# A change to a kernel

A Trainium2 kernel in raw Bass. Each change is traced through the code before it is run; then its result is given, and at the end why.

## The inputs

The reference program's inputs, by name, type and shape:

~~~text
x: float32 [16, 1024, 256]
adj: float32 [16, 1024, 1024]
L0_gnn_W1: float32 [5, 256, 512]
L0_gnn_b1: float32 [5, 512]
L0_gnn_W2: float32 [5, 512, 256]
L0_gnn_b2: float32 [5, 256]
L0_gnn_fusion_w: float32 [5]
L1_gnn_W: float32 [256, 256]
L1_gnn_bW: float32 [256]
L1_gnn_wai: float32 [1, 256]
L1_gnn_bai: float32 [1]
L1_gnn_waj: float32 [1, 256]
L1_gnn_baj: float32 [1]
L2_gnn_eps: float32 [1]
L2_gnn_W1: float32 [256, 512]
L2_gnn_b1: float32 [512]
L2_gnn_W2: float32 [512, 256]
L2_gnn_b2: float32 [256]
L3_gnn_epsilon: float32 []
L3_gnn_W1: float32 [256, 1024]
L3_gnn_b1: float32 [1024]
L3_gnn_rms_weight: float32 [1024]
L3_gnn_W2: float32 [1024, 256]
L3_gnn_b2: float32 [256]
~~~

## The kernel

This version passes the check below. Parts that the changes do not touch are left out, as marked.

~~~python
from contextlib import ExitStack
import concourse.bass as bass
from concourse import mybir
F32 = mybir.dt.float32
F32R = mybir.dt.float32r
ALU = mybir.AluOpType
ACT = mybir.ActivationFunctionType
AX = mybir.AxisListType
P = 128
GRAPHS, NODES, D = 16, 1024, 256
NT = NODES // P
DT = D // P
HALF = 512
QUARTER = 256
NQ = NODES // QUARTER
HID2, HID3 = 512, 1024
HT2, HT3 = HID2 // P, HID3 // P
LN_EPS, RMS_EPS = 1e-5, 1e-6
SLOPE = 0.2
MASKED, SINK = -9.0e15, -1.0e9
L0_NODES, L0_HID = 25, 512
GROUP_RUNS = [[(0, 25)], [(0, 9)], [(0, 1), (9, 6)], [(6, 3), (12, 3)], [(3, 3), (9, 3)]]
NG = len(GROUP_RUNS)
PAD = 32
PER = P // PAD
T0 = GRAPHS // PER
def group_size(g):
    return sum(n for _, n in GROUP_RUNS[g])
def row(ap):
    return ap.rearrange("(a n) -> a n", a=1)
def adj_resnorm(nc, x, adj, L0_W1, L0_b1, L0_W2, L0_b2, L0_fusion_w, W, bW, wai, bai, waj, baj,
                eps2, L2_W1, L2_b1, L2_W2, L2_b2, eps3, L3_W1, L3_b1, rms_w, L3_W2, L3_b2, out):
    x_l0 = nc.dram_tensor("x_after_l0", (GRAPHS, L0_NODES, D), F32, kind="Internal").ap()
    with ExitStack() as ctx:
        def sb(name, shape, dt=F32, c=ctx):
            return c.enter_context(nc.sbuf_tensor(name, shape, dt))
        def sem(name):
            return ctx.enter_context(nc.semaphore(name))
# ... lines 39 to 56 left out
        banks = [ctx.enter_context(nc.psum_tensor(f"bank{i}", [P, HALF], F32)) for i in range(8)]
# ... lines 58 to 65 left out
def prologue(nc, ctx, sem, banks, ident, ones, WT_hi, WT_lo, W12_hi, W12_lo, W13_hi, W13_lo,
# ... lines 67 to 70 left out
    ROWS = T0 * P
    KH = L0_HID // P
    with ExitStack() as pro:
        def sb(name, shape, dt=F32):
            return pro.enter_context(nc.sbuf_tensor(name, shape, dt))
# ... lines 76 to 95 left out
        AT = sb("AT", [P, NG, T0, P])
        XaT = [sb(f"XaT{g}", [P, DT, GRAPHS * group_size(g)]) for g in range(NG)]
        H1 = sb("H1", [P, 2, KH, T0 * PER, PAD])
        Z = sb("Z", [P, 2, T0, D])
# ... lines 100 to 121 left out
        with nc.Block() as block:
            @block.sync
            def _(sp):
                sp.wait_ge(s_zero, 2)
                for b in range(GRAPHS):
                    t, i = b // PER, b % PER
                    rows = slice(PAD * i, PAD * i + L0_NODES)
                    sp.dma_start(A0[rows, 0, b, 0:L0_NODES],
                                 adj[b, 0:L0_NODES, 0:L0_NODES]).then_inc(s_aload, 16)
                    sp.dma_start(X0[rows, t, :], x[b, 0:L0_NODES, :]).then_inc(s_aload, 16)
                sp.dma_start(G1[:], L0_W1.rearrange("g (t p) n -> p g t n", p=P)).then_inc(s_gload, 16)
                sp.dma_start(G2[:], L0_W2.rearrange("g (t p) n -> p g t n", p=P)).then_inc(s_gload, 16)
                sp.dma_start(W12_f[:], L2_W1.rearrange("(t p) n -> p t n", p=P)).then_inc(s_wload, 16)
                sp.dma_start(W13_f[:], L3_W1.rearrange("(t p) n -> p t n", p=P)).then_inc(s_wload, 16)
                sp.dma_start(W22[:], L2_W2.rearrange("(t p) n -> p t n", p=P)).then_inc(s_wload, 16)
                sp.dma_start(W23[:], L3_W2.rearrange("(t p) n -> p t n", p=P)).then_inc(s_wload, 16)
                sp.wait_ge(s_acc, NG * T0)
                for b in range(GRAPHS):
                    t, i = b // PER, b % PER
                    rows = slice(PAD * i, PAD * i + L0_NODES)
                    sp.dma_start(x_l0[b], X0[rows, t, :]).then_inc(s_store, 16)
                sp.wait_ge(s_store, 16 * GRAPHS)
                sp.wait_ge(s_wload, 16 * w_loads)
            @block.scalar
            def _(act):
                act.dma_start(W_nat[:], W.rearrange("(t p) n -> p t n", p=P)).then_inc(s_wload, 16)
                def column(dst, src):
                    act.dma_start(dst, src).then_inc(s_cload, 16)
# ... lines 150 to 219 left out
                def step(ins):
                    steps[0] += 1
                    ins.then_inc(s_dve, 1)
                    dve.wait_ge(s_dve, steps[0])
# ... lines 224 to 261 left out
                def bank():
                    dve.wait_ge(s_mm, n[0] + 1)
                    n[0] += 1
                    return banks[(n[0] - 1) % 6]
# ... lines 266 to 302 left out
            def _(pe):
                n = [0]
                def bank():
                    if n[0] >= 6:
                        pe.wait_ge(s_ev, n[0] - 5)
                    n[0] += 1
                    return banks[(n[0] - 1) % 6]
# ... lines 310 to 362 left out
                def hidden(g, h):
                    size = GRAPHS * group_size(g)
                    pe.wait_ge(s_ev, 4 + NG + DT * (g + 1))
                    for m in range(KH):
                        if h >= 2:
                            pe.wait_ge(s_hev, h - 1)
                        for d in range(DT):
                            last = nc.tensor.matmul(banks[6 + h % 2][:, 0:size], G1[:, g, d, m * P:(m + 1) * P],
                                                    XaT[g][:, d, :], start=(d == 0), stop=(d == DT - 1))
                        last.then_inc(s_hmm, 1)
                        h += 1
                    return h
                h = hidden(0, h)
                for g in range(NG):
# ... lines 377 to 386 left out
                    for t in range(T0):
                        dst = bank()
                        nc.tensor.matmul(dst[:, 0:D], AT[:, g, t, :], Z[:, g % 2, t, :],
                                         start=True, stop=True).then_inc(s_mm, 1)
def layers(nc, sb, sem, banks, ident, ones, WT_hi, WT_lo, W12_hi, W12_lo, W13_hi, W13_lo,
           W22, W23, b12, b13, rms_col, bW_row, b22_row, b23_row, v_rows, c_cols,
           cI2_hi, cI2_lo, cI3, neg_half, x, adj, x_l0, out):
    att = sb("att", [P, NT, NODES])
# ... lines 395 to 403 left out
    neg_mask = sb("neg_mask", [P, NODES])
    x_raw = sb("x_raw", [P, 2, D])
    prod = sb("prod", [P, D])
    bias_tmp = sb("bias_tmp", [P, D])
# ... lines 408 to 423 left out
    out_bank = [banks[6], banks[7]]
    s_att_in = [sem(f"adj_rows_loaded{t}") for t in range(NT)]
    s_col_in = [sem(f"adj_cols_loaded{i}") for i in range(2)]
    s_x_in = [sem(f"x_loaded{t}") for t in range(NT)]
    s_raw_in = [sem(f"x_raw_loaded{i}") for i in range(2)]
    s_stored = [sem(f"out_stored{t}") for t in range(NT)]
    s_turned = [sem(f"turn_bank_written{i}") for i in range(2)]
    s_turn_hi = [sem(f"turn_bank_hi_taken{i}") for i in range(2)]
    s_turn_free = [sem(f"turn_bank_lo_taken{i}") for i in range(2)]
    s_agg = [None] + [sem(f"agg_steps_l{n}") for n in (1, 2, 3)]
    s_agg_h0 = sem("agg_first_half")
    s_a_hi, s_a_lo = sem("a_hi_ready"), sem("a_lo_ready")
    s_hid_mm, s_hid_act = sem("hidden_bank_written"), sem("hidden_bank_read")
    s_sq_sum, s_rms = sem("squares_added"), sem("rms_factor")
    s_scaled, s_silu = sem("hidden_scaled"), sem("hidden_silu")
    s_out_mm, s_out_read = sem("out_bank_written"), sem("out_bank_read")
    s_var, s_rstd, s_y = sem("variance"), sem("rstd"), sem("normed")
    s_x_hi, s_x_lo, s_bias = sem("x_hi"), sem("x_lo"), sem("bias_added")
    s_diag = sem("diagonal_added")
    s_raw_used, s_var0, s_rstd0 = sem("x_raw_used"), sem("variance0"), sem("rstd0")
    s_aj, s_masked = sem("aj_columns"), sem("scores_masked")
    s_top, s_exp, s_sink_arg, s_sink, s_den = sem("row_tops"), sem("exps"), sem("sink_arg"), sem("sink"), sem("denominators")
    s_dve = sem("vector_steps")
    LN = NT
    TURNS = 2 * NT + 1 + NQ
    TURN_AJ, TURN_RMS = NT + 1, 2 * NT + 1
    AGG = NT - 1
    HID = NQ * (HT2 + HT3)
    STEPS_FIRST = 3 * NT + 5 + 2 * NT + 2
    STEPS = STEPS_FIRST + 3 * 2 * NT
    def steps_by(k):
        return min(k + 1, AGG)
    def adj_use(k):
        return NT + k + (1 if k >= 1 else 0)
    def turn(b, last, u):
        return 1 + b * TURNS + u - (1 if last and u > TURN_AJ else 0)
    def split_count(b, last, u):
        return 1 + b * TURN_RMS + u - (1 if last and u > TURN_AJ else 0)
    with nc.Block() as block:
        @block.sync
        def _(sp):
            def load_x(dst, b, t, done):
                if t == 0:
                    sp.dma_start(dst[0:L0_NODES], x_l0[b]).then_inc(done, 16)
                    sp.dma_start(dst[L0_NODES:P], x[b, L0_NODES:P, :]).then_inc(done, 16)
                else:
                    sp.dma_start(dst, x[b, t * P:(t + 1) * P, :]).then_inc(done, 16)
            def load_raw(b, prior=True):
                for t in range(NT):
                    if t >= 2:
                        sp.wait_ge(s_raw_used, b * NT + t - 1)
                    elif prior:
                        sp.wait_ge(s_raw_used, b * NT)
                    load_x(x_raw[:, t % 2, :], b, t, s_raw_in[t % 2])
            def load_rows(b):
                for t in range(NT):
                    sp.dma_start(att[:, t, :], adj[b, t * P:(t + 1) * P, :]).then_inc(s_att_in[t], 16)
            def load_col(b, k):
                sp.dma_start(adj_col[:, k % 2], adj[b, :, k * P:(k + 1) * P].rearrange("(t p) m -> p t m", p=P))\
                  .then_inc(s_col_in[k % 2], 16)
            def graph(b, last):
                load_col(b, 0)
                load_col(b, 1)
                if not last:
                    load_raw(b + 1)
                    sp.wait_ge(s_turned[1], turn(b, last, NT))
                    load_rows(b + 1)
                for k in range(2, NT):
                    sp.wait_ge(s_turned[1], turn(b, last, adj_use(k - 2) + 1))
                    load_col(b, k)
                for t in range(NT):
                    sp.wait_ge(s_y, b * 4 * LN + 3 * LN + t + 1)
                    sp.dma_start(out[b, t * P:(t + 1) * P, :], x_res[:, t, :]).then_inc(s_stored[t], 16)
                    if t >= 2 and not last:
                        next_x(b, t - 2)
                if not last:
                    next_x(b, NT - 2)
                    next_x(b, NT - 1)
            def next_x(b, t):
                sp.wait_ge(s_stored[t], (b + 1) * 16)
                load_x(x_res[:, t, :], b + 1, t, s_x_in[t])
            load_raw(0, prior=False)
            load_rows(0)
            for t in range(NT):
                load_x(x_res[:, t, :], 0, t, s_x_in[t])
            with sp.Fori(0, GRAPHS - 1) as b:
                graph(b, False)
            graph(GRAPHS - 1, True)
            for t in range(NT):
                sp.wait_ge(s_stored[t], GRAPHS * 16)
        @block.tensor
        def _(pe):
            def turn_begin(i, b, last, u):
                if i == 0:
                    pe.wait_ge(s_turn_free[0], turn(b, last, u))
                else:
                    pe.wait_ge(s_turn_free[1], split_count(b, last, min(u, TURN_RMS)))
                    if u > TURN_RMS:
                        pe.wait_ge(s_scaled, b * NQ * HT3 + (u - TURN_RMS) * HT3)
            def turn_att(b, last, k):
                for i in range(2):
                    turn_begin(i, b, last, k)
                    for j in range(4):
                        mm = nc.tensor.transpose(turn_bank[i][:, j * P:(j + 1) * P],
                                                 att[:, 4 * i + j, k * P:(k + 1) * P], ident[:])
                    mm.then_inc(s_turned[i], 1)
            def turn_col(b, last, k):
                pe.wait_ge(s_diag, b * NT + k + 1)
                for i in range(2):
                    turn_begin(i, b, last, adj_use(k))
                    for j in range(4):
                        mm = nc.tensor.transpose(turn_bank[i][:, j * P:(j + 1) * P],
                                                 adj_col[:, k % 2, 4 * i + j, :], ident[:])
                    mm.then_inc(s_turned[i], 1)
            def aj_rows(aj_count, begin):
                pe.wait_ge(s_aj, aj_count)
                for i in range(2):
                    begin(i)
                    for j in range(4):
                        t = 4 * i + j
                        mm = nc.tensor.matmul(turn_bank[i][:, j * P:(j + 1) * P], aj[:, t:t + 1].to_broadcast([P, P]),
                                              ident[:], start=True, stop=True)
                    mm.then_inc(s_turned[i], 1)
            def agg_step(layer, k, h, first, last_k):
                for d in range(DT):
                    dst = agg_bank[d][h]
                    cols = slice(h * HALF, (h + 1) * HALF)
                    hi, lo = x_hi[:, k, d * P:(d + 1) * P], x_lo[:, k, d * P:(d + 1) * P]
                    extra = layer == 2 and k // 4 == h
                    nc.tensor.matmul(dst[:], hi, mt_hi[:, k, cols], start=first, stop=False)
                    nc.tensor.matmul(dst[:], hi, mt_lo[:, k, cols], start=False, stop=False)
# ... lines 555 to 562 left out
            def aggregate(b, last, layer):
                turned = {1: turn_att, 2: turn_col}.get(layer)
                for k in range(NT):
                    if turned and k + 2 < NT:
                        turned(b, last, k + 2)
                    if turned:
                        use = k if layer == 1 else adj_use(k)
                        pe.wait_ge(s_turn_free[0], turn(b, last, use + 1))
                        pe.wait_ge(s_turn_free[1], split_count(b, last, use + 1))
                    pe.wait_ge(s_x_lo, b * 3 * LN + (layer - 1) * LN + k + 1)
                    if k < NT - 2:
                        agg_step(layer, k, 0, k == 0, False)
                        agg_step(layer, k, 1, k == 0, False).then_inc(s_agg[layer], 1)
                agg_step(layer, NT - 2, 0, False, False)
                agg_step(layer, NT - 1, 0, False, True).then_inc(s_agg_h0, 1)
                agg_step(layer, NT - 2, 1, False, False)
                agg_step(layer, NT - 1, 1, False, True).then_inc(s_agg[layer], 1)
            def split_product(dst, a_cols, w_hi, w_lo, w_cols, hidden):
                for d in range(DT):
                    ah, al = a_hi[:, d, a_cols], a_lo[:, d, a_cols]
                    wh, wl = w_hi[:, d, w_cols], w_lo[:, d, w_cols]
                    for n, (l, r) in enumerate(((wh, ah), (wh, al), (wl, ah)) if hidden else ((ah, wh), (ah, wl), (al, wh))):
                        mm = nc.tensor.matmul(dst, l, r, start=(d == 0 and n == 0), stop=(d == DT - 1 and n == 2))
                return mm
            def a_ready(b, layer, h):
                pe.wait_ge(s_a_lo, b * 6 * DT + ((layer - 1) * 2 + h + 1) * DT)
            def out_free(b, i):
                if i >= 2:
                    pe.wait_ge(s_out_read, b * 3 * LN + i - 1)
            def attention_out(b, t):
                out_free(b, t)
                mm = split_product(out_bank[t % 2][:, 0:D], slice((t % 4) * P, (t % 4 + 1) * P),
                                   WT_hi, WT_lo, slice(0, D), False)
                mm.then_inc(s_out_mm, 1)
            def hidden_tile(b, layer, q, m):
                i = (0 if layer == 2 else NQ * HT2) + q * (HT2 if layer == 2 else HT3) + m
                if i >= 2:
                    pe.wait_ge(s_hid_act, b * HID + i - 1)
                w_hi, w_lo = (W12_hi, W12_lo) if layer == 2 else (W13_hi, W13_lo)
                mm = split_product(hid_bank[i % 2][:, 0:QUARTER], slice((q % 2) * QUARTER, (q % 2 + 1) * QUARTER),
                                   w_hi, w_lo, slice(m * P, (m + 1) * P), True)
                mm.then_inc(s_hid_mm, 1)
            def second_product(b, layer, q, between=None):
                W2, tiles = (W22, HT2) if layer == 2 else (W23, HT3)
                for j in range(2):
                    out_free(b, (layer - 1) * NT + 2 * q + j)
                for m in range(tiles):
                    if layer == 2:
                        pe.wait_ge(s_hid_act, b * HID + q * HT2 + m + 1)
                    else:
                        pe.wait_ge(s_silu, b * NQ * HT3 + q * HT3 + m + 1)
                    for j in range(2):
                        mm = nc.tensor.matmul(out_bank[j][:, 0:D], hid[:, q % 2, m, j * P:(j + 1) * P], W2[:, m, :],
                                              start=(m == 0), stop=(m == tiles - 1))
                        if m == tiles - 1:
                            mm.then_inc(s_out_mm, 1)
                    if between and m in between:
                        between[m]()
            def rms_sum(b, last, q):
                pe.wait_ge(s_sq_sum, b * NQ * (HT3 - 1) + (q + 1) * (HT3 - 1))
                turn_begin(0, b, last, TURN_RMS + q)
                for j in range(2):
                    mm = nc.tensor.matmul(turn_bank[0][:, j:j + 1], sq_sum[:, q % 2, j * P:(j + 1) * P], ones[:, 0:1],
                                          start=True, stop=True)
                mm.then_inc(s_turned[0], 1)
            def rms_row(b, last, q):
                pe.wait_ge(s_rms, b * NQ + q + 1)
                turn_begin(1, b, last, TURN_RMS + q)
                for j in range(2):
                    mm = nc.tensor.matmul(turn_bank[1][:, j * P:(j + 1) * P],
                                          rms[:, q % 2, j:j + 1].to_broadcast([P, P]), ident[:], start=True, stop=True)
                mm.then_inc(s_turned[1], 1)
            def graph(b, last):
                pe.wait_ge(s_exp, (b + 1) * NT)
                turn_att(b, last, 0)
                turn_att(b, last, 1)
                aggregate(b, last, 1)
                turn_col(b, last, 0)
                a_ready(b, 1, 0)
                for t in range(NT // 2):
                    attention_out(b, t)
                if not last:
                    aj_rows(b + 2, lambda i: turn_begin(i, b, last, TURN_AJ))
                turn_col(b, last, 1)
                a_ready(b, 1, 1)
                for t in range(NT // 2, NT):
                    attention_out(b, t)
                aggregate(b, last, 2)
                a_ready(b, 2, 0)
                for q in range(NQ):
                    if q == 2:
                        a_ready(b, 2, 1)
                    for m in range(HT2):
                        hidden_tile(b, 2, q, m)
                    if q >= 1:
                        second_product(b, 2, q - 1)
                second_product(b, 2, NQ - 1)
                aggregate(b, last, 3)
                a_ready(b, 3, 0)
                for q in range(NQ):
                    if q == 2:
                        a_ready(b, 3, 1)
                    for m in range(HT3):
                        hidden_tile(b, 3, q, m)
                        if q >= 1 and m == 2:
                            rms_sum(b, last, q - 1)
                        if q >= 1 and m == 4:
                            rms_row(b, last, q - 1)
                    if q == NQ - 1:
                        second_product(b, 3, q - 1, {2: lambda: rms_sum(b, last, NQ - 1),
                                                     6: lambda: rms_row(b, last, NQ - 1)})
                    elif q >= 1:
                        second_product(b, 3, q - 1)
                second_product(b, 3, NQ - 1)
            pe.sem_inc(s_agg[3], AGG)
            aj_rows(1, lambda i: None)
            with pe.Fori(0, GRAPHS - 1) as b:
                graph(b, False)
            graph(GRAPHS - 1, True)
        @block.scalar
        def _(act):
            def turn_hi(b, last, use, k):
                for i in range(2):
                    act.wait_ge(s_turned[i], turn(b, last, use + 1))
                    nc.scalar.activation(mt_hi[:, k, i * HALF:(i + 1) * HALF], turn_bank[i][:], ACT.Copy)\
                      .then_inc(s_turn_hi[i], 1)
            def take_att(b, last, k):
                act.wait_ge(s_agg[3], b * AGG + steps_by(k))
                turn_hi(b, last, k, k)
            def take_col(b, last, k):
                act.wait_ge(s_agg[1], b * AGG + steps_by(k))
                turn_hi(b, last, adj_use(k), k)
            def aj_copy(count):
                for i in range(2):
                    act.wait_ge(s_turned[i], count + 1)
                    nc.scalar.activation(aj_row[:, i * HALF:(i + 1) * HALF], turn_bank[i][:], ACT.Copy)\
                      .then_inc(s_turn_hi[i], 1)
            def agg_hi(b, layer, h):
                if h == 0:
                    act.wait_ge(s_agg_h0, b * 3 + layer)
                else:
                    act.wait_ge(s_agg[layer], (b + (1 if layer == 3 else 0)) * AGG + AGG)
                if h == 1:
                    used, count = {1: (s_out_mm, b * 3 * NT + NT // 2),
                                   2: (s_hid_mm, b * HID + NQ // 2 * HT2),
                                   3: (s_hid_mm, b * HID + NQ * HT2 + NQ // 2 * HT3)}[layer]
                    act.wait_ge(used, count)
                for d in range(DT):
                    nc.scalar.activation(a_hi[:, d, :], agg_bank[d][h][:], ACT.Copy).then_inc(s_a_hi, 1)
            def x_high(b, norm, t):
                act.wait_ge(s_y, b * 4 * LN + norm * LN + t + 1)
                nc.scalar.activation(x_hi[:, t, :], x_res[:, t, :], ACT.Copy).then_inc(s_x_hi, 1)
            def exp(b, t):
                act.wait_ge(s_top, b * NT + t + 1)
                nc.scalar.activation(att[:, t, :], att[:, t, :], ACT.Exp, bias=neg_top[:, t:t + 1],
                                     accum_out=total[:, t:t + 1]).then_inc(s_exp, 1)
            def sink_exp(b):
                act.wait_ge(s_sink_arg, b + 1)
                nc.scalar.activation(sink[:], sink_arg[:], ACT.Exp).then_inc(s_sink, 1)
            def relu(b, q):
                for m in range(HT2):
                    i = q * HT2 + m
                    act.wait_ge(s_hid_mm, b * HID + i + 1)
                    nc.scalar.activation(hid[:, q % 2, m, :], hid_bank[i % 2][:, 0:QUARTER], ACT.Relu,
                                         bias=b12[:, m:m + 1]).then_inc(s_hid_act, 1)
            def hidden_and_square(b, last, q, m):
                i = NQ * HT2 + q * HT3 + m
                src = hid_bank[i % 2][:, 0:QUARTER]
                act.wait_ge(s_hid_mm, b * HID + i + 1)
                nc.scalar.activation(hid[:, q % 2, m, :], src, ACT.Identity, bias=b13[:, m:m + 1])
                n = q * (HT3 - 1) + m
                if m == 0:
                    dst = sq_sum[:, q % 2, :]
                else:
                    if m >= 3:
                        act.wait_ge(s_sq_sum, b * NQ * (HT3 - 1) + n - 2)
                    elif q >= 1:
                        act.wait_ge(s_sq_sum, b * NQ * (HT3 - 1) + q * (HT3 - 1))
                    dst = sq[:, m % 2, :]
                nc.scalar.activation(dst, src, ACT.Square, bias=b13[:, m:m + 1])\
                  .then_inc(s_hid_act, 1)
            def silu(b, q, m):
                act.wait_ge(s_scaled, b * NQ * HT3 + q * HT3 + m + 1)
                nc.scalar.activation(hid[:, q % 2, m, :], hid[:, q % 2, m, :], ACT.Silu).then_inc(s_silu, 1)
            def graph(b, last):
                x_high(b, 0, 0)
                x_high(b, 0, 1)
                for k in range(NT):
                    take_att(b, last, k)
                    if k + 2 < NT:
                        x_high(b, 0, k + 2)
                agg_hi(b, 1, 0)
                take_col(b, last, 0)
                if not last:
                    aj_copy(turn(b, last, TURN_AJ))
                agg_hi(b, 1, 1)
                take_col(b, last, 1)
                take_col(b, last, 2)
                x_high(b, 1, 0)
                x_high(b, 1, 1)
                for k in range(3, NT):
                    take_col(b, last, k)
                    x_high(b, 1, k - 1)
                x_high(b, 1, NT - 1)
                agg_hi(b, 2, 0)
                relu(b, 0)
                relu(b, 1)
                agg_hi(b, 2, 1)
                if not last:
                    exp(b + 1, 0)
                relu(b, 2)
                x_high(b, 2, 0)
                x_high(b, 2, 1)
                if not last:
                    exp(b + 1, 1)
                relu(b, 3)
                x_high(b, 2, 2)
                x_high(b, 2, 3)
                if not last:
                    exp(b + 1, 2)
                x_high(b, 2, 4)
                x_high(b, 2, 5)
                if not last:
                    exp(b + 1, 3)
                x_high(b, 2, 6)
                x_high(b, 2, 7)
                if not last:
                    for t in range(4, NT):
                        exp(b + 1, t)
                    sink_exp(b + 1)
                agg_hi(b, 3, 0)
                for q in range(NQ):
                    for m in range(HT3):
                        hidden_and_square(b, last, q, m)
                        if q >= 1 and m >= 5:
                            silu(b, q - 1, m - 5)
                    if q == 1:
                        agg_hi(b, 3, 1)
                    if q >= 1:
                        for m in range(3, HT3):
                            silu(b, q - 1, m)
                for m in range(HT3):
                    silu(b, NQ - 1, m)
            aj_copy(0)
            for t in range(NT):
                exp(0, t)
            sink_exp(0)
            with act.Fori(0, GRAPHS - 1) as b:
                graph(b, False)
            graph(GRAPHS - 1, True)
        @block.gpsimd
        def _(pool):
            def hold(place):
                nc.gpsimd.tensor_tensor(held_pool[:, place:place + 1], ones[:, 0:1], ones[:, 1:2], ALU.add)
            def rstd_of(b, norm, t):
                pool.wait_ge(s_var, b * 3 * LN + (norm - 1) * LN + t + 1)
                nc.gpsimd.tensor_tensor(rstd[:, t:t + 1], ve[:, t:t + 1], neg_half[:, 0:1], ALU.pow).then_inc(s_rstd, 1)
            def x_low(b, norm, t):
                pool.wait_ge(s_x_hi, b * 3 * LN + norm * LN + t + 1)
                nc.gpsimd.tensor_tensor(x_lo[:, t, :], x_res[:, t, :], x_hi[:, t, :].bitcast(F32),
                                        ALU.subtract).then_inc(s_x_lo, 1)
            def add_bias(b, norm, t):
                if norm == 0:
                    if t == 0:
                        pool.wait_ge(s_den, b + 1)
                    if t >= 1:
                        pool.wait_ge(s_bias, b * 4 * LN + 2 * t)
                    hold(NT + t)
                    nc.gpsimd.tensor_scalar(bias_tmp[:], bW_row[:], covered[:, t:t + 1], None, ALU.mult)\
                      .then_inc(s_bias, 1)
                    bias = bias_tmp[:]
                    pool.wait_ge(s_bias, b * 4 * LN + 2 * t + 1)
                else:
                    bias = (b22_row if norm == 1 else b23_row)[:]
                nc.gpsimd.tensor_tensor(x_res[:, t, :], x_res[:, t, :], bias, ALU.add).then_inc(s_bias, 1)
            def diagonal(b, k):
                pool.wait_ge(s_col_in[k % 2], b * 16 * (NT // 2) + 16 * (k // 2 + 1))
                own = adj_col[:, k % 2, k, :]
                nc.gpsimd.tensor_tensor(own, own, cI3[:], ALU.add).then_inc(s_diag, 1)
            def rstd0_of(b):
                pool.wait_ge(s_var0, b + 1)
                nc.gpsimd.tensor_tensor(rstd0[:], ve0[:], neg_half[:, 0:NT], ALU.pow).then_inc(s_rstd0, 1)
            def add_square(b, q, m):
                pool.wait_ge(s_hid_act, b * HID + NQ * HT2 + q * HT3 + m + 1)
                if m >= 2:
                    pool.wait_ge(s_sq_sum, b * NQ * (HT3 - 1) + q * (HT3 - 1) + m - 1)
                total_sq = sq_sum[:, q % 2, :]
                nc.gpsimd.tensor_tensor(total_sq, total_sq, sq[:, m % 2, :], ALU.add).then_inc(s_sq_sum, 1)
            def rms_of(b, last, q):
                pool.wait_ge(s_turn_free[0], turn(b, last, TURN_RMS + q + 1))
                nc.gpsimd.tensor_tensor(rms[:, q % 2, :], ms[:, q % 2, :], neg_half[:, 0:2], ALU.pow).then_inc(s_rms, 1)
            def graph(b, last):
                for t in range(NT):
                    x_low(b, 0, t)
                    add_bias(b, 0, t)
                diagonal(b, 0)
                diagonal(b, 1)
                if not last:
                    rstd0_of(b + 1)
                for t in range(4):
                    rstd_of(b, 1, t)
                for t in range(NT):
                    if t + 2 < NT:
                        diagonal(b, t + 2)
                    x_low(b, 1, t)
                    if t + 4 < NT:
                        rstd_of(b, 1, t + 4)
                    add_bias(b, 1, t)
                for q in range(NQ):
                    rstd_of(b, 2, 2 * q)
                    rstd_of(b, 2, 2 * q + 1)
                    for t in (2 * q, 2 * q + 1):
                        x_low(b, 2, t)
                        add_bias(b, 2, t)
                for q in range(NQ):
                    for m in range(1, HT3):
                        add_square(b, q, m)
                        if q >= 1 and m == 2:
                            rms_of(b, last, q - 1)
                            if q >= 2:
                                rstd_of(b, 3, 2 * q - 4)
                                rstd_of(b, 3, 2 * q - 3)
                rms_of(b, last, NQ - 1)
                for t in range(NT - 4, NT):
                    rstd_of(b, 3, t)
            rstd0_of(0)
            with pool.Fori(0, GRAPHS - 1) as b:
                graph(b, False)
            graph(GRAPHS - 1, True)
        @block.vector
        def _(dve):
            taken = [0]
            def step(base, ins):
                taken[0] += 1
                ins.then_inc(s_dve, 1)
                dve.wait_ge(s_dve, base + taken[0])
            holds = [0]
            def hold():
                holds[0] = (holds[0] + 1) % 8
                nc.vector.tensor_copy(held[:, holds[0]:holds[0] + 1], ones[:, 0:1])
            def turn_lo(b, last, use, k):
                for i in range(2):
                    dve.wait_ge(s_turn_hi[i], split_count(b, last, use + 1))
                    cols = slice(i * HALF, (i + 1) * HALF)
                    nc.vector.tensor_tensor(mt_lo[:, k, cols], turn_bank[i][:], mt_hi[:, k, cols].bitcast(F32),
                                            ALU.subtract).then_inc(s_turn_free[i], 1)
            def aj_scaled(count):
                for i in range(2):
                    dve.wait_ge(s_turn_hi[i], count + 1)
                    nc.vector.tensor_scalar(aj_row2[:, i * HALF:(i + 1) * HALF], turn_bank[i][:], SLOPE, None,
                                            ALU.mult).then_inc(s_turn_free[i], 1)
            def agg_lo(b, layer, h):
                n = ((layer - 1) * 2 + h) * DT
                for d in range(DT):
                    dve.wait_ge(s_a_hi, b * 6 * DT + n + d + 1)
                    nc.vector.tensor_tensor(a_lo[:, d, :], agg_bank[d][h][:], a_hi[:, d, :].bitcast(F32),
                                            ALU.subtract).then_inc(s_a_lo, 1)
            def residual(b, layer, t):
                i = (layer - 1) * NT + t
                dve.wait_ge(s_out_mm, b * 3 * LN + i + 1)
                dve.wait_ge(s_bias, b * 4 * LN + (2 * t + 2 if layer == 1 else layer * LN + t + 1))
                src = out_bank[i % 2][:, 0:D]
                if layer == 1:
                    ins = nc.vector.scalar_tensor_tensor(out=x_res[:, t, :], in0=src, scalar=rden[:, t:t + 1],
                                                         in1=x_res[:, t, :], op0=ALU.mult, op1=ALU.add)
                else:
                    ins = nc.vector.tensor_tensor(x_res[:, t, :], src, x_res[:, t, :], ALU.add)
                ins.then_inc(s_out_read, 1)
            def statistics(b, layer, t, base):
                dve.wait_ge(s_out_read, b * 3 * LN + (layer - 1) * NT + t + 1)
                step(base, nc.vector.bn_stats(stat[:, t % 2, :], x_res[:, t, :]))
                hold()
                step(base, nc.vector.bn_aggr(mv[:, t, :], stat[:, t % 2, :]))
                nc.vector.tensor_scalar(ve[:, t:t + 1], mv[:, t, 1:2], LN_EPS, None, ALU.add).then_inc(s_var, 1)
            def normalize(b, layer, t):
                dve.wait_ge(s_rstd, b * 3 * LN + (layer - 1) * LN + t + 1)
                nc.vector.tensor_scalar(x_res[:, t, :], x_res[:, t, :], mv[:, t, 0:1], rstd[:, t:t + 1],
                                        ALU.subtract, ALU.mult).then_inc(s_y, 1)
            def normalize0(b, t):
                dve.wait_ge(s_x_in[t], b * (32 if t == 0 else 16) + (32 if t == 0 else 16))
                nc.vector.tensor_scalar(x_res[:, t, :], x_res[:, t, :], mv0[:, t, 0:1], rstd0[:, t:t + 1],
                                        ALU.subtract, ALU.mult).then_inc(s_y, 1)
            def attention_sums(b, t, base):
                raw_counts = ((NT // 2) * 16 + 16, (NT // 2) * 16)[t % 2]
                done = 16 * (t // 2 + 1) + (16 if t % 2 == 0 else 0)
                dve.wait_ge(s_raw_in[t % 2], b * raw_counts + done)
                src = x_raw[:, t % 2, :]
                step(base, nc.vector.bn_stats(stat0[:, t % 2, :], src))
                hold()
                step(base, nc.vector.bn_aggr(mv0[:, t, :], stat0[:, t % 2, :]))
                mean = mv0[:, t, 0:1]
                step(base, nc.vector.scalar_tensor_tensor(out=prod[:], in0=src, scalar=mean, in1=v_rows[:, 0, :],
                                                          op0=ALU.subtract, op1=ALU.mult, accum_out=qi[:, t:t + 1]))
                ins = nc.vector.scalar_tensor_tensor(out=prod[:], in0=src, scalar=mean, in1=v_rows[:, 1, :],
                                                     op0=ALU.subtract, op1=ALU.mult, accum_out=qj[:, t:t + 1])
                ins.then_inc(s_raw_used, 1)
            def attention_columns(b, base):
                dve.wait_ge(s_raw_used, (b + 1) * NT)
                nc.vector.tensor_scalar(ve0[:], mv0[:, :, 1], LN_EPS, None, ALU.add).then_inc(s_var0, 1)
                dve.wait_ge(s_rstd0, b + 1)
                step(base, nc.vector.tensor_tensor(aj[:], qj[:], rstd0[:], ALU.mult))
                step(base, nc.vector.tensor_tensor(ai[:], qi[:], rstd0[:], ALU.mult))
                nc.vector.tensor_scalar(aj[:], aj[:], c_cols[:, 1:2], None, ALU.add).then_inc(s_aj, 1)
                step(base, nc.vector.tensor_scalar(ai[:], ai[:], c_cols[:, 0:1], None, ALU.add))
                step(base, nc.vector.tensor_scalar(shift[:], ai[:], SLOPE - 1.0, None, ALU.mult))
                step(base, nc.vector.tensor_scalar(floor[:], ai[:], -1.0, SINK, ALU.mult, ALU.add))
            def scores(b, t, base):
                dve.wait_ge(s_att_in[t], (b + 1) * 16)
                step(base, nc.vector.tensor_scalar(neg_mask[:], att[:, t, :], 0.0, MASKED, ALU.is_le, ALU.mult))
                step(base, nc.vector.scalar_tensor_tensor(out=att[:, t, :], in0=aj_row2[:], scalar=shift[:, t:t + 1],
                                                          in1=aj_row[:], op0=ALU.add, op1=ALU.max))
                hold()
                nc.vector.tensor_tensor_reduce(out=att[:, t, :], in0=att[:, t, :], in1=neg_mask[:],
                                               scale=1.0, scalar=-3.0e38, op0=ALU.add, op1=ALU.max,
                                               accum_out=top[:, t:t + 1]).then_inc(s_masked, 1)
                dve.wait_ge(s_masked, b * NT + t + 1)
                nc.vector.tensor_scalar(neg_top[:, t:t + 1], top[:, t:t + 1], floor[:, t:t + 1], -1.0,
                                        ALU.max, ALU.mult).then_inc(s_top, 1)
            def denominators(b, base):
                dve.wait_ge(s_top, (b + 1) * NT)
                nc.vector.tensor_tensor(sink_arg[:], floor[:], neg_top[:], ALU.add).then_inc(s_sink_arg, 1)
                dve.wait_ge(s_exp, (b + 1) * NT)
                dve.wait_ge(s_sink, b + 1)
                step(base, nc.vector.tensor_tensor(den[:], total[:], sink[:], ALU.add))
                step(base, nc.vector.reciprocal(rden[:], den[:]))
                nc.vector.tensor_tensor(covered[:], total[:], rden[:], ALU.mult).then_inc(s_den, 1)
            def mean_square(b, last, q):
                dve.wait_ge(s_turned[0], turn(b, last, TURN_RMS + q + 1))
                nc.vector.tensor_scalar(ms[:, q % 2, :], turn_bank[0][:, 0:2], 1.0 / HID3, RMS_EPS, ALU.mult, ALU.add)\
                  .then_inc(s_turn_free[0], 1)
            def scale_hidden(b, last, q, m):
                if m == 0:
                    dve.wait_ge(s_turned[1], turn(b, last, TURN_RMS + q + 1))
                dve.wait_ge(s_hid_act, b * HID + NQ * HT2 + q * HT3 + m + 1)
                h = hid[:, q % 2, m, :]
                ins = nc.vector.scalar_tensor_tensor(out=h, in0=h, scalar=rms_col[:, m:m + 1],
                                                     in1=turn_bank[1][:, 0:QUARTER], op0=ALU.mult, op1=ALU.mult)
                ins.then_inc(s_scaled, 1)
            def graph(b, last, base):
                normalize0(b, 0)
                normalize0(b, 1)
                for k in range(NT):
                    turn_lo(b, last, k, k)
                    if k + 2 < NT:
                        normalize0(b, k + 2)
                    if k >= 1 and not last:
                        attention_sums(b + 1, k - 1, base)
                agg_lo(b, 1, 0)
                if not last:
                    attention_sums(b + 1, NT - 1, base)
                    attention_columns(b + 1, base)
                turn_lo(b, last, adj_use(0), 0)
                for t in range(NT // 2):
                    residual(b, 1, t)
                if not last:
                    aj_scaled(split_count(b, last, TURN_AJ))
                agg_lo(b, 1, 1)
                turn_lo(b, last, adj_use(1), 1)
                for t in range(4):
                    statistics(b, 1, t, base)
                for t in range(NT // 2, NT):
                    residual(b, 1, t)
                normalize(b, 1, 0)
                normalize(b, 1, 1)
                for t in range(2, NT):
                    turn_lo(b, last, adj_use(t), t)
                    normalize(b, 1, t)
                    if t + 2 < NT:
                        statistics(b, 1, t + 2, base)
                agg_lo(b, 2, 0)
                if not last:
                    dve.wait_ge(s_turn_free[0], turn(b, last, TURN_AJ + 1))
                    dve.wait_ge(s_turn_free[1], split_count(b, last, TURN_AJ + 1))
                    scores(b + 1, 0, base)
                agg_lo(b, 2, 1)
                for q in range(NQ):
                    residual(b, 2, 2 * q)
                    residual(b, 2, 2 * q + 1)
                    statistics(b, 2, 2 * q, base)
                    statistics(b, 2, 2 * q + 1, base)
                    normalize(b, 2, 2 * q)
                    normalize(b, 2, 2 * q + 1)
                    if not last and q < NQ - 1:
                        scores(b + 1, q + 1, base)
                if not last:
                    for t in range(4, NT):
                        scores(b + 1, t, base)
                    denominators(b + 1, base)
                agg_lo(b, 3, 0)
                for q in range(NQ):
                    if q == NQ - 1:
                        mean_square(b, last, q)
                    if q >= 1:
                        residual(b, 3, 2 * q - 2)
                        residual(b, 3, 2 * q - 1)
                    if q < NQ - 1:
                        mean_square(b, last, q)
                    if q >= 1 and q < NQ - 1:
                        for t in (2 * q - 2, 2 * q - 1):
                            statistics(b, 3, t, base)
                        for t in (2 * q - 2, 2 * q - 1):
                            normalize(b, 3, t)
                    for m in range(HT3):
                        scale_hidden(b, last, q, m)
                        if q == 0 and m == 2:
                            agg_lo(b, 3, 1)
                for t in (NT - 2, NT - 1):
                    residual(b, 3, t)
                for t in range(NT - 4, NT):
                    statistics(b, 3, t, base)
                for t in range(NT - 4, NT):
                    normalize(b, 3, t)
            for t in range(NT):
                attention_sums(0, t, 0)
            attention_columns(0, 0)
            aj_scaled(0)
            for i in range(2):
                dve.wait_ge(s_turn_free[i], 1)
# ... lines 1081 to 1084 left out
            with dve.Fori(0, GRAPHS - 1) as b:
                taken[0] = 0
                graph(b, False, b * STEPS + STEPS_FIRST)
                assert taken[0] == STEPS
            taken[0] = 0
            graph(GRAPHS - 1, True, (GRAPHS - 1) * STEPS + STEPS_FIRST)
_INS = ['x', 'adj', 'L0_gnn_W1', 'L0_gnn_b1', 'L0_gnn_W2', 'L0_gnn_b2', 'L0_gnn_fusion_w', 'L1_gnn_W',
        'L1_gnn_bW', 'L1_gnn_wai', 'L1_gnn_bai', 'L1_gnn_waj', 'L1_gnn_baj', 'L2_gnn_eps', 'L2_gnn_W1',
        'L2_gnn_b1', 'L2_gnn_W2', 'L2_gnn_b2', 'L3_gnn_epsilon', 'L3_gnn_W1', 'L3_gnn_b1',
        'L3_gnn_rms_weight', 'L3_gnn_W2', 'L3_gnn_b2']
def kernel(**inputs):
# ... lines 1096 to 1101 left out
    for name in _INS:
# ... lines 1103 to 1106 left out
        args.append(nc.dram_tensor(f"in_{name}", a.shape, _mybir.dt.from_np(a.dtype), kind="ExternalInput").ap())
    out = nc.dram_tensor("out", (GRAPHS, NODES, D), F32, kind="ExternalOutput").ap()
# ... lines 1109 to 1112 left out
~~~

## The check

Each version is built for the chip and then run in the instruction-level simulator with its race detector on. The run must end, and the outputs must be finite and agree with the reference within bounds. A version can fail by a data race, a semaphore race, a deadlock, NaN or inf, wrong values, a read of memory that it has not written, or a refusal by the build. The simulator fills memory that was never written with NaN and refuses most reads of bytes that still belong to an earlier tile.

## Change 1, to the kernel above

~~~diff
--- before.py
+++ after.py
@@ -446,7 +446,7 @@
     s_dve = sem("vector_steps")
     LN = NT
     TURNS = 2 * NT + 1 + NQ
-    TURN_AJ, TURN_RMS = NT + 1, 2 * NT + 1
+    TURN_AJ, TURN_RMS = 2 * NT, 2 * NT + 1
     AGG = NT - 1
     HID = NQ * (HT2 + HT3)
     STEPS_FIRST = 3 * NT + 5 + 2 * NT + 2
@@ -454,7 +454,7 @@
     def steps_by(k):
         return min(k + 1, AGG)
     def adj_use(k):
-        return NT + k + (1 if k >= 1 else 0)
+        return NT + k
     def turn(b, last, u):
         return 1 + b * TURNS + u - (1 if last and u > TURN_AJ else 0)
     def split_count(b, last, u):
@@ -641,13 +641,13 @@
                 a_ready(b, 1, 0)
                 for t in range(NT // 2):
                     attention_out(b, t)
-                if not last:
-                    aj_rows(b + 2, lambda i: turn_begin(i, b, last, TURN_AJ))
                 turn_col(b, last, 1)
                 a_ready(b, 1, 1)
                 for t in range(NT // 2, NT):
                     attention_out(b, t)
                 aggregate(b, last, 2)
+                if not last:
+                    aj_rows(b + 2, lambda i: turn_begin(i, b, last, TURN_AJ))
                 a_ready(b, 2, 0)
                 for q in range(NQ):
                     if q == 2:
@@ -753,8 +753,6 @@
                         x_high(b, 0, k + 2)
                 agg_hi(b, 1, 0)
                 take_col(b, last, 0)
-                if not last:
-                    aj_copy(turn(b, last, TURN_AJ))
                 agg_hi(b, 1, 1)
                 take_col(b, last, 1)
                 take_col(b, last, 2)
@@ -765,6 +763,8 @@
                     x_high(b, 1, k - 1)
                 x_high(b, 1, NT - 1)
                 agg_hi(b, 2, 0)
+                if not last:
+                    aj_copy(turn(b, last, TURN_AJ))
                 relu(b, 0)
                 relu(b, 1)
                 agg_hi(b, 2, 1)
@@ -789,8 +789,9 @@
                 if not last:
                     for t in range(4, NT):
                         exp(b + 1, t)
+                agg_hi(b, 3, 0)
+                if not last:
                     sink_exp(b + 1)
-                agg_hi(b, 3, 0)
                 for q in range(NQ):
                     for m in range(HT3):
                         hidden_and_square(b, last, q, m)
@@ -857,17 +858,17 @@
                     add_bias(b, 0, t)
                 diagonal(b, 0)
                 diagonal(b, 1)
+                for t in range(3):
+                    rstd_of(b, 1, t)
+                diagonal(b, 2)
+                for t in range(NT):
+                    x_low(b, 1, t)
+                    add_bias(b, 1, t)
+                    if t + 3 < NT:
+                        diagonal(b, t + 3)
+                        rstd_of(b, 1, t + 3)
                 if not last:
                     rstd0_of(b + 1)
-                for t in range(4):
-                    rstd_of(b, 1, t)
-                for t in range(NT):
-                    if t + 2 < NT:
-                        diagonal(b, t + 2)
-                    x_low(b, 1, t)
-                    if t + 4 < NT:
-                        rstd_of(b, 1, t + 4)
-                    add_bias(b, 1, t)
                 for q in range(NQ):
                     rstd_of(b, 2, 2 * q)
                     rstd_of(b, 2, 2 * q + 1)
@@ -1005,32 +1006,34 @@
                     turn_lo(b, last, k, k)
                     if k + 2 < NT:
                         normalize0(b, k + 2)
-                    if k >= 1 and not last:
-                        attention_sums(b + 1, k - 1, base)
+                    if k >= 4 and not last:
+                        attention_sums(b + 1, k - 4, base)
                 agg_lo(b, 1, 0)
-                if not last:
-                    attention_sums(b + 1, NT - 1, base)
-                    attention_columns(b + 1, base)
                 turn_lo(b, last, adj_use(0), 0)
                 for t in range(NT // 2):
                     residual(b, 1, t)
-                if not last:
-                    aj_scaled(split_count(b, last, TURN_AJ))
                 agg_lo(b, 1, 1)
                 turn_lo(b, last, adj_use(1), 1)
-                for t in range(4):
-                    statistics(b, 1, t, base)
+                statistics(b, 1, 0, base)
+                statistics(b, 1, 1, base)
                 for t in range(NT // 2, NT):
                     residual(b, 1, t)
                 normalize(b, 1, 0)
                 normalize(b, 1, 1)
+                statistics(b, 1, 2, base)
+                statistics(b, 1, 3, base)
                 for t in range(2, NT):
                     turn_lo(b, last, adj_use(t), t)
                     normalize(b, 1, t)
                     if t + 2 < NT:
                         statistics(b, 1, t + 2, base)
+                    if t < 6 and not last:
+                        attention_sums(b + 1, t + 2, base)
+                if not last:
+                    attention_columns(b + 1, base)
                 agg_lo(b, 2, 0)
                 if not last:
+                    aj_scaled(split_count(b, last, TURN_AJ))
                     dve.wait_ge(s_turn_free[0], turn(b, last, TURN_AJ + 1))
                     dve.wait_ge(s_turn_free[1], split_count(b, last, TURN_AJ + 1))
                     scores(b + 1, 0, base)
@@ -1047,8 +1050,9 @@
                 if not last:
                     for t in range(4, NT):
                         scores(b + 1, t, base)
+                agg_lo(b, 3, 0)
+                if not last:
                     denominators(b + 1, base)
-                agg_lo(b, 3, 0)
                 for q in range(NQ):
                     if q == NQ - 1:
                         mean_square(b, last, q)
~~~

### Trace

Step 1. The hunks, in order.
- `TURN_AJ` goes from `NT + 1` = 9 to `2 * NT` = 16. `TURN_RMS` stays 17.
- `adj_use(k)` becomes `NT + k`, so uses 8..15 of the two turn banks.
- PE `graph`: `aj_rows(b + 2, ...)` moves behind `aggregate(b, last, 2)`. It touches `turn_bank`, `s_aj`, `s_turned`.
- ACT: `aj_copy` moves behind `agg_hi(b, 2, 0)`. It touches `aj_row`, `s_turn_hi`.
- ACT: `agg_hi(b, 3, 0)` goes ahead of `sink_exp(b + 1)`.
- Pool: `diagonal(b, 2)` goes ahead of `rstd_of(b, 1, 3)`, later diagonals still follow `add_bias`, and `rstd0_of(b + 1)` follows the layer-1 loop. It touches `adj_col`, `s_diag`, `s_rstd0`.
- DVE: `attention_sums(b + 1, 0..3)` runs at k = 4..7, and `attention_sums(b + 1, 4..7)` inside the `turn_lo(b, last, adj_use(t), t)` loop for t = 2..5. `statistics` is split two and two; `attention_columns` and `aj_scaled` move later. It touches `x_raw`, `mv0`, `qi`, `qj`, `s_raw_used`, `s_dve`.
- DVE: `agg_lo(b, 3, 0)` goes ahead of `denominators`.
- No hunk touches the sync queue.

Step 2. Is the turn-bank numbering still gapless? The per-graph order on PE is now `turn_att` 0..7, `turn_col` 8..15, aj 16, rms 17..20, which is 21 uses. `TURNS` = 2*8 + 1 + 4 = 21. For the last graph use 16 is absent, and `turn` subtracts 1 only for u > 16, so rms use 17 takes number 16 in that graph. ACT takes 8..15 through `take_col` and then aj. DVE does `turn_lo` 8..15 and then `aj_scaled(split_count(b, last, TURN_AJ))`. The three engines agree on the order, so the numbering holds.

Step 3. Does the DVE step count still satisfy `assert taken[0] == STEPS`? `attention_sums` is called for k-4 = 0..3 and t+2 = 4..7, so 8 calls of 3 steps = 24. `attention_columns` has 5 steps, `scores` 16, `denominators` 2: the sum is 47, and `STEPS_FIRST` = 24 + 5 + 16 + 2 = 47. `statistics` for layer 1 covers 0, 1, 2, 3 and then 4..7, so 24 calls over the layers take 48 steps. `STEPS` = 47 + 48 = 95. The assertion is met.

Step 4. Can an early `attention_sums(b + 1, 0)` destroy a mean still needed by `normalize0(b, t)`? At k = 4 `normalize0(b, 6)` has been issued, and `mv0[:, 0, :]` was read by `normalize0(b, 0)` long before. `normalize0(b, 7)` follows at k = 5 and reads only `mv0[:, 7]`, which is rewritten in the later loop. The later move gives these reads more room, not less.

Step 5. Who feeds `attention_sums(b + 1, t)`? The sync queue does, through `load_raw(b + 1)`, which has a two-slot `x_raw`. For t >= 2 it does `sp.wait_ge(s_raw_used, b * NT + t - 1)` with its own argument b + 1. Taking b = 0 in the loop, the waits are:
- t = 0, 1: `s_raw_used` >= 8, met by the opening `attention_sums(0, 0..7)`.
- t = 2: 9; t = 3: 10; t = 4: 11; t = 5: 12.
- t = 6: 13; t = 7: 14.
Each `attention_sums` call adds 1. Values 9..12 come from sums 0..3 of graph 1, issued at DVE k = 4..7. Value 13 comes from `attention_sums(1, 4)`, which now stands at t = 2 of the `turn_lo` loop.

Step 6. What does DVE need in order to get there? Before that call, the loop at t = 2 begins with `turn_lo(b, last, adj_use(2), 2)`. This waits `s_turn_hi[0] >= split_count(0, False, 11)` = 1 + 11 = 12. Graph 0 raises `s_turn_hi[0]` from 1 (the initial `aj_copy(0)`) through uses 0..9 to 11. The twelfth increment is use 10, done by ACT in `take_col(b, last, 2)`. That call waits `s_turned[0] >= turn(0, False, 11)` = 12, produced by PE `turn_col(b, last, 2)`.

Step 7. What does `turn_col(0, False, 2)` need? It begins with `pe.wait_ge(s_diag, b * NT + k + 1)`, which is 3. The third increment is Pool `diagonal(b, 2)`, which waits `s_col_in[0] >= 0 + 16 * (2 // 2 + 1)` = 32. `load_col(0, 0)` has given 16. The other 16 must come from `load_col(0, 2)`.

Step 8. Where does the sync queue issue `load_col(0, 2)`? In `graph`, the order is `load_col(b, 0)`, `load_col(b, 1)`, then `load_raw(b + 1)`, then `sp.wait_ge(s_turned[1], turn(b, last, NT))` and `load_rows(b + 1)`, and only then `for k in range(2, NT)` with `load_col(b, k)`. The wait for 13 inside `load_raw(1)` at t = 6 therefore stands in front of `load_col(0, 2)` on one queue's instruction stream.

Step 9. Can anything else supply the missing count? The only printed increment of `s_raw_used` is `ins.then_inc(s_raw_used, 1)` in `attention_sums`. After the first eight and the four at k = 4..7 the value is 12. All further calls follow `turn_lo(..., 2)` in DVE program order. The only increments of `s_col_in` are in `load_col`, all on the sync stream. The closed circle is:
- SP waits `s_raw_used` >= 13, holding 12;
- DVE waits `s_turn_hi[0]` >= 12, holding 11;
- ACT waits `s_turned[0]` >= 12, holding 11;
- PE waits `s_diag` >= 3, holding 2;
- Pool waits `s_col_in[0]` >= 32, holding 16, which only SP can raise.
No timing alters this, since every link is a program-order or count dependency. Before the change the sums 0..6 stood in the `turn_att` loop and the seventh index right after it, so the wait for 13 was met without column 2.

Step 10. Might an earlier fault appear in graph 0 before this point? Pool reaches `diagonal(b, 2)` after `rstd_of(b, 1, 0..2)`. `s_var` for t = 0, 1 comes from the first pair of `statistics`, and for t = 2 from the pair after the first two `normalize` calls. `normalize(b, 1, 0)` needs only `rstd_of` 0, so nothing blocks there. `turn_col(b, last, 1)` now waits for turn-bank number 10, freed by `turn_lo(adj_use(0))`, as step 2 ordered. The split `statistics` calls reuse `stat[:, t % 2]` only after a `step` wait on the preceding `bn_aggr`.

Step 11. The remaining moves lie beyond the stall. `aj_rows` writes the banks after `turn_begin`. `attention_columns` waits on `rstd0_of`, whose predecessors `x_low(b, 1, 7)` and `add_bias(b, 1, 7)` need `normalize(b, 1, 7)`, which DVE has already issued. `agg_hi(b, 3, 0)` ahead of `sink_exp` takes its data from PE and needs nothing from the sink. None of these adds a second circle on the printed lines.

Step 12. Weighing: numbering, step counts and the early overwrites close. The circle of steps 5 to 9 is certain in the first trip of the loop and lies ahead of every other moved piece. The forecast is a hang in graph 0, with SP in `load_raw(1)` at t = 6 and the four compute engines behind column block 2. The left-out lines add no printed increment that could break it.

Verdict before the run: it deadlocks (chance of passing: 2 in 100).

### Result

The version deadlocked.

~~~text
DeadlockException: Deadlock detected!
simulate(): machine quiescent with 12 timeline(s) still parked — deadlock:
  Core 0: PE waits for PL, PL waits for SP, SP waits for DVE, DVE waits for ACT, ACT waits for PE.
  The program has branches, so an instruction said to be still to come may never run.
  Core 0: PE is stuck at I-1598 (RegisterAlu, just before kernel.py:535): diagonal_added (Sem172) is 2 and must be >= 3. PL I-5119 (TensorTensor, kernel.py:842) adds 1 on each pass of its loop, and PL is stuck in that loop at I-5131; 15 more instructions would add to it.
  Core 0: PL is stuck at I-5131 (TensorTensor, kernel.py:842): adj_cols_loaded0 (Sem126) is 16 and must be >= 32. SP I-919 (DMACopy, kernel.py:482) adds 16 on each pass of its loop, and SP is stuck in that l
~~~

## Trying a fix

Steps 5 to 9 found this fault: `diagonal_added` 2 of 3 is PE's wait for Pool, and `adj_cols_loaded0` 16 of 32 is Pool's for SP. The printed message is cut there. SP must issue columns 2 and 3 before raw tiles 6 and 7.

~~~diff
--- before.py
+++ after.py
@@ -469,6 +469,6 @@
                 else:
                     sp.dma_start(dst, x[b, t * P:(t + 1) * P, :]).then_inc(done, 16)
-            def load_raw(b, prior=True):
-                for t in range(NT):
+            def load_raw(b, prior=True, tiles=range(NT)):
+                for t in tiles:
                     if t >= 2:
                         sp.wait_ge(s_raw_used, b * NT + t - 1)
@@ -486,5 +486,5 @@
                 load_col(b, 1)
                 if not last:
-                    load_raw(b + 1)
+                    load_raw(b + 1, tiles=range(NT - 2))
                     sp.wait_ge(s_turned[1], turn(b, last, NT))
                     load_rows(b + 1)
@@ -492,4 +492,6 @@
                     sp.wait_ge(s_turned[1], turn(b, last, adj_use(k - 2) + 1))
                     load_col(b, k)
+                    if not last and k in (4, 5):
+                        load_raw(b + 1, tiles=(k + 2,))
                 for t in range(NT):
                     sp.wait_ge(s_y, b * 4 * LN + 3 * LN + t + 1)
~~~

Raw tiles 0 to 5 need only sums 0 to 3. Tile 6 now follows column 4 and waits for sum 4, which needs column 2; tile 7 follows column 5 and waits for sum 5, which needs column 3. Sums 6 and 7 find their tiles before turns 14 and 15. Slot guards and counts are unchanged. The remaining risk is a fault among the moved attention and sink pieces that the stall hid; their printed waits appear ordered. Chance of passing: 88 in 100.

The patched version passed the check.

The run confirms that the patch cures the fault, and its diff leaves every move of change 1 in place; it was not run on a chip. "need only sums 0 to 3" is false for tiles 0 and 1, which wait for the previous graph's eight sums. No other printed place needs mending.

## Why change 1 failed

The rule comes from the code: each stream runs its waits in program order, so a buffer-reuse wait holds back every load behind it. Before the change, the sums that free the last two raw tiles needed no column beyond 0 and 1. The Trainium skill's page on debugging hangs names unsatisfiable semaphore waits as a cause of hangs, so a chip would hang too (not run).

The trace in hindsight. The forecast of a deadlock was right, and steps 5 to 9 decided it.

Step 1 is false in "No hunk touches the sync queue": the sync stream calls `adj_use(k - 2)`, so for k = 3 in graph 0 its wait falls from 12 to 11.

Step 12 is false in "lies ahead of every other moved piece": sums 0..3 and the `statistics` calls for t = 2 and 3 are moved and come before the stall, as steps 5 and 10 themselves treat them.

The patched version leaves alone the numbering, the step counts and the moves of steps 2, 3, 4, 10 and 11, so its pass supports those steps together, none of them alone. Step 12 set the left-out lines aside openly.

To carry over. When a consumer's increments are moved behind work that needs a later load, check every wait on that count in the loading stream: a wait issued ahead of that load closes a circle if its count needs one of the moved increments, even if the loading code was not edited.
